# A change to a kernel

A Trainium2 kernel in Tile for eight cores. Each change is traced through the code before it is run; then its result is given, and at the end why.

## The inputs

From the reference program:

~~~python
kernel_name = 'mk_decoder_preln_d1_seqx_r4_af5845'
~~~

The reference program's inputs, by name, type and shape, before any split over the cores:

~~~text
x: bfloat16 [8, 112, 1024]
ctx_4096: bfloat16 [8, 375, 1024]
L0_attn_W_in: bfloat16 [4096, 1024]
L0_attn_conv_w: bfloat16 [2048, 4]
L0_attn_conv_b: bfloat16 [2048]
L0_attn_W_x: bfloat16 [96, 2048]
L0_attn_W_dt: bfloat16 [2048, 64]
L0_attn_b_dt: bfloat16 [2048]
L0_attn_A_log: bfloat16 [2048, 16]
L0_attn_D: bfloat16 [2048]
L0_attn_W_out: bfloat16 [1024, 2048]
L0_ffn_router_weight: bfloat16 [64, 1024]
L0_ffn_router_bias: bfloat16 [64]
L0_ffn_expert_bias: bfloat16 [64, 1024]
~~~

## The kernel

This version passes the check below.

~~~python
import concourse.bass as bass
import concourse.tile as tile
from concourse import mybir
from concourse.masks import make_identity
BF = mybir.dt.bfloat16
F32 = mybir.dt.float32
A = mybir.AluOpType
ACT = mybir.ActivationFunctionType
AX = mybir.AxisListType
ET = mybir.EngineType
RG = [list(range(8))]
ALL = ("core_a", "core_b", "hbm")
L = 112
H = 1024
N = 16
LK = 375
GR = [(0, 2), (2, 3), (5, 3)]
def input_shard_spec():
    return {
        "ctx_4096": (ALL, None, None),
        "L0_attn_conv_w": (ALL, None),
        "L0_attn_conv_b": (ALL,),
        "L0_attn_W_x": (None, ALL),
        "L0_attn_W_dt": (ALL, None),
        "L0_attn_b_dt": (ALL,),
        "L0_attn_A_log": (ALL, None),
        "L0_attn_D": (ALL,),
        "L0_attn_W_out": (None, ALL),
    }
def kernel(tc, ins, outs):
    nc = tc.nc
    with (
        tc.sbuf_pool(name="const", bufs=1) as cp,
        tc.sbuf_pool(name="work", bufs=2) as wp,
        tc.sbuf_pool(name="big", bufs=1) as bigp,
        tc.psum_pool(name="pm", bufs=2) as pm,
        tc.psum_pool(name="py", bufs=2) as py,
        tc.psum_pool(name="pb", bufs=2) as pb,
        tc.tile_pool(name="dram", bufs=1, space=bass.MemoryType.DRAM) as dp,
        tc.manual_schedule(engines={ET.Activation, ET.PE, ET.DVE, ET.Pool, ET.SP}),
    ):
        body(tc, nc, ins, outs[0], cp, wp, bigp, pm, py, pb, dp)
def body(tc, nc, ins, out, cp, wp, bigp, pm, py, pb, dp):
    x, ctx = ins["x"], ins["ctx_4096"]
    W_in, W_x, W_dt, W_out = (ins["L0_attn_" + k] for k in ("W_in", "W_x", "W_dt", "W_out"))
    V, P, T, SY = nc.vector, nc.gpsimd, nc.tensor, nc.sync
    S = nc.scalar
    pid = SY.partition_id()
    def mt(shape, dt, name):
        return pm.tile(shape, dt, tag="m", name=name)
    def bt(shape, dt, name):
        return pb.tile(shape, dt, tag="b", name=name)
    def yt(shape, dt, name):
        return py.tile(shape, dt, tag="y", name=name)
    def flat(ap):
        return ap.rearrange("p a b -> p (a b)")
    xl = [wp.tile([L, N * L], BF, tag="bd", name="xl%d" % b, bufs=6)[:, 0:H] for b in range(5)]
    for b in range(2):
        S.dma_start(out=xl[b], in_=x[b, :, :])
    S.preload_act_table_set("natural_log_exp_and_others")
    wraw = bigp.tile([128, 4, H], BF, name="wraw", offset=22528)
    for i, off in enumerate((0, 128)):
        SY.dma_start(out=wraw[:, i, :], in_=W_in[bass.ds(pid * 256 + off, 128), :])
    wx = cp.tile([96, 256], BF, name="wx")
    SY.dma_start(out=wx[:], in_=W_x[:, :])
    for b in range(2, 5):
        SY.dma_start(out=xl[b], in_=x[b, :, :])
    wdt = cp.tile([128, 2, 64], BF, name="wdt")
    SY.dma_start(out=wdt[:], in_=W_dt[:, :].rearrange("(c p) r -> p c r", p=128))
    xown = cp.tile([L, H], BF, name="xown")
    SY.dma_start(out=xown[:], in_=x[bass.ds(pid, 1), :, :].rearrange("b l h -> (b l) h"))
    hTa = wp.tile([128, 5, 8 * L], BF, tag="da", name="hTa", bufs=3)
    worw = wp.tile([128, 8, 256], BF, tag="da", name="worw", bufs=3)
    for i, off in enumerate((2048, 2176)):
        SY.dma_start(out=wraw[:, 2 + i, :], in_=W_in[bass.ds(pid * 256 + off, 128), :])
    SY.dma_start(out=worw[:], in_=W_out[:, :].rearrange("(c p) d -> p c d", p=128))
    ident = cp.tile([128, 128], BF, name="ident")
    make_identity(nc, ident[:])
    mhalf = cp.tile([128, 1], F32, name="mhalf")
    V.memset(mhalf[:], -0.5)
    ones = cp.tile([1, 336], BF, name="ones")
    V.memset(ones[:], 1.0)
    eps6 = cp.tile([128, 1], F32, name="eps6")
    V.memset(eps6[:], 1e-6)
    eps5 = cp.tile([128, 1], F32, name="eps5")
    V.memset(eps5[:], 1e-5)
    alog = cp.tile([128, 2, N], BF, name="alog")
    P.dma_start(out=alog[:], in_=ins["L0_attn_A_log"][:, :].rearrange("(c p) n -> p c n", p=128))
    cw = cp.tile([128, 2, 4], BF, name="cw")
    P.dma_start(out=cw[:], in_=ins["L0_attn_conv_w"][:, :].rearrange("(c p) k -> p c k", p=128))
    cb = cp.tile([128, 2], BF, name="cb")
    P.dma_start(out=cb[:], in_=ins["L0_attn_conv_b"][:].rearrange("(c p) -> p c", p=128))
    dvec = cp.tile([128, 2], BF, name="dvec")
    P.dma_start(out=dvec[:], in_=ins["L0_attn_D"][:].rearrange("(c p) -> p c", p=128))
    bdt = cp.tile([1, 256], BF, name="bdt")
    P.dma_start(out=bdt[:], in_=ins["L0_attn_b_dt"][:].unsqueeze(0))
    xpad = cp.tile([128, 2, 8, 115], BF, name="xpad")
    V.memset(xpad[:, :, :, 0:3], 0.0)
    G = cp.tile([96, 96], BF, name="G")
    cdiag = cp.tile([128, 2, 4, 128], BF, name="cdiag")
    ddiag = cp.tile([128, 2, 128], BF, name="ddiag")
    aneg = cp.tile([128, 2, N], F32, name="aneg")
    dvf = cp.tile([128, 2], F32, name="dvf")
    cbf = cp.tile([128, 2], F32, name="cbf")
    hT = bigp.tile([128, 8, 8 * L], BF, name="hT", offset=0)
    hTv = hT[:].rearrange("p b (k l) -> p b k l", k=8)
    winT = bigp.tile([128, 8, 512], BF, name="winT", offset=14336)
    wxT = cp.tile([128, 2, 96], BF, name="wxT")
    wdtT = cp.tile([64, 256], BF, name="wdtT")
    u = cp.tile([128, 2, 8, L], BF, name="u")
    sg = cp.tile([128, 2, 8, L], BF, name="sg")
    ysb = [cp.tile([128, 8, L], BF, name="ysb%d" % c) for c in range(2)]
    yall = [cp.tile([128, 8, L], BF, name="yall%d" % c) for c in range(2)]
    cscr = dp.tile([8, N, L], BF, name="cscr")
    bscr = [dp.tile([L, N * L], BF, name="bscr%d" % i) for i in range(3)]
    def win_part(c, eng):
        pt = bt([128, 8, 128], BF, "wtp%d" % c)
        for k in range(8):
            T.transpose(pt[:, k, :], wraw[:, c, k * 128 : (k + 1) * 128], ident[:])
        if eng is V:
            V.tensor_copy(winT[:, :, c * 128 : (c + 1) * 128], pt[:])
        else:
            S.copy(winT[:, :, c * 128 : (c + 1) * 128], pt[:])
    def stats(src, name):
        st = wp.tile([128, 2, 6], F32, tag="st", name=name)
        n = src.shape[0]
        for j in range(2):
            V.bn_stats(st[0:n, j, :], src[:, j * 512 : (j + 1) * 512])
        mv = wp.tile([128, 2], F32, tag="mv", name=name + "mv", bufs=3)
        V.bn_aggr(mv[0:n, :], st[0:n].rearrange("p a b -> p (a b)"))
        return mv
    def rstd_of(mv, name):
        ve = wp.tile([L, 1], F32, tag="ve", name=name + "e")
        V.tensor_scalar(ve[:], mv[0:L, 1:2], 1e-5, None, A.add)
        r = wp.tile([L, 1], F32, tag="rs", name=name, bufs=3)
        P.tensor_tensor(r[:], ve[:], mhalf[0:L, 0:1], A.pow)
        return r
    def h_transpose(h, pt):
        for k in range(8):
            T.transpose(pt[:, k, :], h[:, k * 128 : (k + 1) * 128], ident[0:L, 0:L])
    zz = cp.tile([128, 512], BF, name="zz")
    V.memset(zz[:], 0.0)
    def warm(n, cols):
        t = bt([128, 512], F32, "warm")
        for i in range(n):
            T.matmul(t[:, 0:cols], zz[:, 0:128], zz[:, 0:cols], start=True, stop=True)
    sv = {}
    def proj(ps, col, rhs, n):
        for k in range(8):
            T.matmul(ps, winT[:, k, col * 128 : (col + 1) * 128], rhs(k), start=(k == 0), stop=(k == 7))
    def rhs_of(gi):
        b0, nb = GR[gi]
        if gi < 2:
            return lambda k: hTav[:, b0 : b0 + nb, k, :]
        return lambda k: hTv[:, b0 : b0 + nb, k, :]
    def u_proj(gi, c, evac):
        u_mm(gi, c)
        u_ev(gi, c, evac)
    def u_mm(gi, c):
        b0, nb = GR[gi]
        ps = (mt if gi == 2 else yt)([128, nb, L], F32, "xp")
        proj(ps[:], c, rhs_of(gi), nb * L)
        sv["xp%d" % c] = ps
    def u_ev(gi, c, evac):
        b0, nb = GR[gi]
        ps = sv["xp%d" % c]
        dst = xpad[:, c, b0 : b0 + nb, 3:115]
        if evac is V:
            V.tensor_copy(dst, ps[:])
        else:
            S.copy(dst, ps[:])
    def u_conv(gi, c, fn):
        b0, nb = GR[gi]
        pc = mt([128, nb, L], F32, "cv")
        for j in range(4):
            T.matmul(pc[:], cdiag[:, c, j, :], xpad[:, c, b0 : b0 + nb, j : j + L], start=(j == 0), stop=(j == 3))
        if fn is None:
            sv["cv%d" % c] = pc
        else:
            S.activation(u[:, c, b0 : b0 + nb, :], pc[:], fn, bias=cbf[:, c : c + 1])
    ssm = [None, None, None]
    def head_x(gi, eng=None):
        b0, nb = GR[gi]
        px = mt([96, nb * L], F32, "ssmp")
        for c in range(2):
            T.matmul(px[:], wxT[:, c, :], flat(u[:, c, b0 : b0 + nb, :]), start=(c == 0), stop=(c == 1))
        sm = wp.tile([96, nb * L], BF, tag="smine", name="smine")
        (S.copy if eng is None else eng.tensor_copy)(sm[:], px[:])
        every = wp.tile([96, 8, nb * L], BF, tag="ssm", name="ssm%d" % gi)
        with tc.collective(replica_groups=RG, shared_outs=[every[:]], sems=1, stream="x%d" % (gi % 2)) as cc:
            (rs,) = cc.sems
            inc = cc.remote_dma_broadcast_einops(every[:], sm[:], remote_sem=rs, repeat="R p f -> S p R f")
            cc.wait_inc(rs, inc, acquire=[every[:]])
        ssm[gi] = every
    def rstd(mv, eng):
        r = wp.tile([L, 1], F32, tag="rs", name="lnr", bufs=3)
        if eng is S:
            S.activation(r[:], mv[0:L, 1:2], ACT.Ln, bias=eps5[0:L, :])
            S.activation(r[:], r[:], ACT.Exp, scale=-0.5)
            return r
        ve = wp.tile([L, 1], F32, tag="ve", name="lnre")
        V.tensor_scalar(ve[:], mv[0:L, 1:2], 1e-5, None, A.add)
        P.tensor_tensor(r[:], ve[:], mhalf[0:L, 0:1], A.pow)
        return r
    def normed(src, mv, r):
        h = wp.tile([L, H], BF, tag="h", name="h", bufs=3)
        V.tensor_scalar(h[:], src, mv[0:L, 0:1], r[:], A.subtract, A.mult)
        return h
    hTav = hTa[:].rearrange("p b (k l) -> p b k l", k=8)
    def h_tr(h, b, full):
        pt = mt([128, 8, L], BF, "hlp")
        h_transpose(h, pt)
        if full:
            S.copy(hTav[:, b, :, :], pt[:])
        else:
            S.copy(hTav[:, b, 0:4, :], pt[:, 0:4, :])
            V.tensor_copy(hTav[:, b, 4:8, :], pt[:, 4:8, :])
    P.memset(G[:], 0.0)
    P.memset(G[0:64, 0:64], 1.0 / 64.0)
    P.memset(G[0:96, 64:96], 1.0 / 16.0)
    for lo, base, cm in ((64, -64, 1), (64, 79, -1), (80, -80, 1)):
        P.affine_select(
            G[:, lo : lo + 16], G[:, lo : lo + 16], pattern=[[0, 16]], compare_op=A.is_ge, fill=0.0, base=base,
            channel_multiplier=cm,
        )
    P.tensor_copy(cbf[:], cb[:])
    cwf = cp.tile([128, 2, 4], F32, name="cwf")
    P.tensor_copy(cwf[:], cw[:])
    P.tensor_copy(dvf[:], dvec[:])
    def mk_cdiag(c):
        for j in range(4):
            V.tensor_scalar(cdiag[:, c, j, :], ident[:], cwf[:, c, j : j + 1], None, A.mult)
    bdiag = {}
    dt_ready = set()
    cbc = {}
    dts = [None] * 3
    dtuTs = [None] * 3
    def st0(gi):
        b0, nb = GR[gi]
        px = (bt if gi == 0 else mt)([96, nb * L], F32, "px")
        for r in range(8):
            T.matmul(px[:], ident[0:96, 0:96], ssm[gi][:, r, :], start=(r == 0), stop=(r == 7))
        sq = wp.tile([96, nb * L], BF, tag="sq", name="sq")
        S.activation(sq[:], px[:], ACT.Square)
        sv["px"], sv["sq"] = px, sq
    def st1p(gi):
        b0, nb = GR[gi]
        pv = (bt if gi == 0 else mt)([96, nb * L], F32, "pvar")
        T.matmul(pv[:], G[:], sv["sq"][:], start=True, stop=True)
        sv["pv"] = pv
    def st1a(gi):
        b0, nb = GR[gi]
        pv = sv["pv"]
        rs = wp.tile([96, nb * L], F32, tag="rms", name="rms", bufs=1)
        S.activation(rs[:], pv[:], ACT.Ln, bias=eps6[0:96, :])
        S.activation(rs[:], rs[:], ACT.Exp, scale=-0.5)
        sv["rs"] = rs
    def st1b(gi):
        b0, nb = GR[gi]
        rs = sv["rs"]
        nT = wp.tile([96, 3, L], BF, tag="nT", name="nT")
        V.tensor_tensor(flat(nT[:, 0:nb, :]), sv["px"][:], rs[:], A.mult)
        sv["nT"] = nT
        dts[gi] = wp.tile([128, 2, 3, L], F32, tag="dt", name="dt%d" % gi)
        dtuTs[gi] = wp.tile([L, 2, 3, 128], BF, tag="dtuT", name="dtuT%d" % gi)
    def st2(gi):
        b0, nb = GR[gi]
        nT = sv["nT"]
        SY.dma_start(out=cscr[b0 : b0 + nb, :, :].rearrange("b n l -> n b l"), in_=nT[80:96, 0:nb, :])
        if gi > 0:
            for bb in range(nb):
                full = bscr[bb][:, :]
                d = bass.AP(full.tensor, full.offset, [[L, N], [N * L + 1, L], [1, 1]])
                with nc.allow_non_contiguous_dma("diag"):
                    SY.dma_start(out=d, in_=nT[64:80, bb, :].unsqueeze(2))
        for bb in range(nb):
            b = b0 + bb
            cbt = wp.tile([128, N * L], BF, tag="cbc", name="cbc%d" % b, bufs=6)
            sv["spl"] = SY.dma_start(out=cbt[:], in_=cscr[b, :, :].rearrange("n l -> (n l)").partition_broadcast(128)).ins
            cbc[b] = cbt
            bd = wp.tile([L, N * L], BF, tag="bd", name="bd%d" % b, bufs=6)
            if gi > 0:
                SY.dma_start(out=bd[:], in_=bscr[bb][:, :])
            bdiag[b] = bd
    def b_local():
        pt = yt([L, 2, 96], BF, "btok")
        for bb in range(2):
            T.transpose(pt[:, bb, :], sv["nT"][:, bb, :], ident[0:96, 0:96])
        bt1 = wp.tile([L, 2, N], BF, tag="bt1", name="bt1", bufs=1)
        S.copy(bt1[:], pt[:, :, 64:80])
        for bb in range(2):
            P.affine_select(
                bdiag[bb][:].rearrange("p (n l) -> p n l", n=N), bt1[:, bb, :].unsqueeze(2).broadcast_to([L, N, L]),
                pattern=[[0, N], [-1, L]], compare_op=A.is_equal, fill=0.0, base=0, channel_multiplier=1,
            )
    def st3(gi, c, tag=None):
        b0, nb = GR[gi]
        pd = (tag or mt)([128, nb * L], F32, "dtp")
        T.matmul(pd[:], wdtT[:, c * 128 : (c + 1) * 128], flat(sv["nT"][0:64, 0:nb, :]), start=True, stop=False)
        T.matmul(pd[:], bdt[0:1, c * 128 : (c + 1) * 128], ones[0:1, 0 : nb * L], start=False, stop=True)
        sv["pd%d" % c] = pd
    def st3a(gi, c):
        nb = GR[gi][1]
        e = wp.tile([128, nb * L], F32, tag="spe", name="spe")
        S.activation(e[:], sv["pd%d" % c][:], ACT.Exp)
        S.activation(e[:], e[:], ACT.Ln, bias=1.0)
        sv["e%d" % c] = e
    def st4(gi, c):
        b0, nb = GR[gi]
        dv = flat(dts[gi][:, c, 0:nb, :])
        V.scalar_tensor_tensor(dv, sv["pd%d" % c][:], 30.0, sv["e%d" % c][:], A.max, A.min)
        du = wp.tile([128, 3, L], BF, tag="du", name="du")
        V.tensor_tensor(flat(du[:, 0:nb, :]), dv, flat(u[:, c, b0 : b0 + nb, :]), A.mult)
        sv["du%d" % c] = du
        dt_ready.add((gi, c))
    def st5(gi, c, eng=None):
        b0, nb = GR[gi]
        pu = (mt if gi else yt)([L, nb, 128], BF, "dup")
        for bb in range(nb):
            T.transpose(pu[:, bb, :], sv["du%d" % c][:, bb, :], ident[:])
        (S.copy if eng is None else eng.tensor_copy)(dtuTs[gi][:, c, 0:nb, :], pu[:])
    gp = {}
    def gate_half(c, q, hh):
        if hh == 0:
            gp[(c, q)] = mt([128, 4, L], F32, "gp")
        ps = gp[(c, q)]
        for k in range(4 * hh, 4 * hh + 4):
            T.matmul(
                ps[:], winT[:, k, (2 + c) * 128 : (3 + c) * 128], hTv[:, 4 * q : 4 * q + 4, k, :],
                start=(k == 0), stop=(k == 7),
            )
    def silu_win(aps):
        S.preload_act_table_set("silu_and_others")
        if aps is None:
            for c in range(2):
                S.activation(u[:, c, 5:8, :], sv["cv%d" % c][:], ACT.Silu, bias=cbf[:, c : c + 1])
        for ap in aps or []:
            v = ap.rearrange("p c b l -> p c (b l)")
            S.activation(v, v, ACT.Silu)
        S.preload_act_table_set("natural_log_exp_and_others")
    def win_part_late(c):
        pt = mt([128, 8, 128], BF, "wtp%d" % c)
        for k in range(8):
            T.transpose(pt[:, k, :], wraw[:, c, k * 128 : (k + 1) * 128], ident[:])
        V.tensor_copy(winT[:, :, c * 128 : (c + 1) * 128], pt[:])
    def late_gate(c):
        yo = flat(ysb[c][:, 0:5, :])
        V.tensor_tensor(yo, yo, flat(sg[:, c, 0:5, :]), A.mult)
    womine = cp.tile([128, 2, H], BF, name="womine")
    def wout_tr(c):
        pt = mt([128, 8, 128], BF, "wop")
        for k in range(8):
            T.transpose(pt[:, k, :], worw[:, k, c * 128 : (c + 1) * 128], ident[:])
        V.tensor_copy(womine[:, c, :], flat(pt[:]))
    woT = bigp.tile([128, 8, 2 * H], BF, name="woT", offset=0)
    def wout_send():
        with tc.collective(replica_groups=RG, shared_outs=[woT[:]], sems=1, stream="h") as cc:
            (rs,) = cc.sems
            inc = cc.remote_dma_broadcast_einops(
                woT[:], womine[:].rearrange("p c h -> p (c h)"), remote_sem=rs, repeat="R p f -> S p R f",
            )
            cc.wait_inc(rs, inc, acquire=[woT[:]])
    cx = cp.tile([128, 3, H], BF, name="cx")
    rw = cp.tile([64, H], BF, name="rw")
    eb = cp.tile([64, H], BF, name="eb")
    rbb = cp.tile([L, 64], BF, name="rbb")
    ctxT = cp.tile([128, 8, LK], BF, name="ctxT")
    rwT = cp.tile([128, 8, 64], BF, name="rwT")
    KC = (128, 128, 119)
    def ctx_load():
        SY.dma_start(out=cx[:, 0:2, :], in_=ctx[0, 0:256, :].rearrange("(c p) h -> p c h", p=128))
        SY.dma_start(out=cx[0:119, 2, :], in_=ctx[0, 256:375, :])
        SY.dma_start(out=rw[:], in_=ins["L0_ffn_router_weight"][:, :])
        SY.dma_start(out=eb[:], in_=ins["L0_ffn_expert_bias"][:, :])
        SY.dma_start(out=rbb[:], in_=ins["L0_ffn_router_bias"][:].partition_broadcast(L))
    nones = cp.tile([128, 128], BF, name="nones")
    cen = {}
    def center_mm(t, n, name):
        pc = mt([128, n], F32, name)
        for k in range(8):
            T.matmul(pc[:], nones[:], t[:, k, :], start=(k == 0), stop=(k == 7))
        cen[name] = [t, n, pc]
    def center_ev(name):
        t, n, pc = cen[name]
        cm = cp.tile([128, n], BF, name=name + "m")
        S.copy(cm[:], pc[:])
        cen[name].append(cm)
    def center_fin(name):
        t, n, pc, cm = cen[name]
        V.tensor_tensor(t[:], t[:], cm[:].unsqueeze(1).broadcast_to([128, 8, n]), A.add)
    cxp = {}
    def ctx_mm(k):
        cxp[k] = mt([128, 2, 384], BF, "cxp")
        for i in range(2):
            for r, n in enumerate(KC):
                T.transpose(
                    cxp[k][:, i, r * 128 : r * 128 + n], cx[0:n, r, (k + i) * 128 : (k + i + 1) * 128], ident[0:n, 0:n]
                )
    def ctx_ev(k):
        S.copy(ctxT[:, k : k + 2, :], cxp[k][:, :, 0:LK])
    def rw_mm():
        cxp["rw"] = mt([128, 8, 64], BF, "rwp")
        for k in range(8):
            T.transpose(cxp["rw"][:, k, :], rw[:, k * 128 : (k + 1) * 128], ident[0:64, 0:64])
    def rw_ev():
        S.copy(rwT[:], cxp["rw"][:])
    zt = wp.tile([L, N * L], BF, tag="bd", name="zt", bufs=6)
    V.memset(zt[:], 0.0)
    V.memset(nones[:], -1.0 / 1024.0)
    def ev_h(b, pt, eng):
        (S.copy if eng is S else V.tensor_copy)(hTav[:, b, :, :], pt[:])
    def tr_h(h, b):
        pt = mt([128, 8, L], BF, "hlp")
        h_transpose(h, pt)
        return pt
    warm(12, 512)
    mv0 = stats(xl[0], "ln0")
    r0 = rstd(mv0, S)
    S.activation(aneg[:], alog[:], ACT.Exp)
    mv1 = stats(xl[1], "ln1")
    r1_ = rstd(mv1, S)
    h0 = normed(xl[0], mv0, r0)
    win_part(0, S)
    h1 = normed(xl[1], mv1, r1_)
    pt0 = tr_h(h0, 0)
    ev_h(0, pt0, S)
    pt1 = tr_h(h1, 1)
    mk_cdiag(0)
    ev_h(1, pt1, V)
    win_part(1, S)
    mv2 = stats(xl[2], "ln2")
    r2 = rstd(mv2, P)
    S.preload_act_table_set("silu_and_others")
    u_mm(0, 0)
    pt = bt([128, 2, 96], BF, "wxp")
    for c in range(2):
        T.transpose(pt[:, c, :], wx[:, c * 128 : (c + 1) * 128], ident[0:96, 0:96])
    u_ev(0, 0, S)
    S.copy(wxT[:], pt[:])
    mv3_ = stats(xl[3], "ln3")
    r3_ = rstd(mv3_, P)
    u_mm(0, 1)
    u_ev(0, 1, S)
    h2 = normed(xl[2], mv2, r2)
    u_conv(0, 0, ACT.Silu)
    mk_cdiag(1)
    u_conv(0, 1, ACT.Silu)
    pt2 = tr_h(h2, 2)
    mv4 = stats(xl[4], "ln4")
    r4 = rstd(mv4, P)
    head_x(0)
    ev_h(2, pt2, S)
    h3 = normed(xl[3], mv3_, r3_)
    pt3 = tr_h(h3, 3)
    ev_h(3, pt3, S)
    h4 = normed(xl[4], mv4, r4)
    pt4 = tr_h(h4, 4)
    warm(4, 256)
    ev_h(4, pt4, V)
    mvo = stats(xown[:], "lno")
    ro = rstd(mvo, P)
    u_mm(1, 0)
    u_ev(1, 0, S)
    u_mm(1, 1)
    u_ev(1, 1, S)
    st0(0)
    ho = normed(xown[:], mvo, ro)
    V.tensor_scalar(aneg[:], aneg[:], -1.0, None, A.mult)
    u_conv(1, 0, ACT.Silu)
    st1p(0)
    u_conv(1, 1, ACT.Silu)
    S.preload_act_table_set("natural_log_exp_and_others")
    pt = mt([128, 8, L], BF, "hop")
    h_transpose(ho, pt)
    mine = wp.tile([128, 8 * L], BF, tag="mm", name="hmine", bufs=3)
    V.tensor_copy(mine[:], flat(pt[:]))
    st1a(0)
    head_x(1, V)
    pt = mt([64, 2, 128], BF, "wdp")
    for c in range(2):
        T.transpose(pt[:, c, :], wdt[:, c, :], ident[:])
    V.tensor_copy(wdtT[:], pt[:].rearrange("p c d -> p (c d)"))
    for c in range(2):
        V.tensor_scalar(ddiag[:, c, :], ident[:], dvf[:, c : c + 1], None, A.mult)
    win_part_late(2)
    st1b(0)
    st2(0)
    st3(0, 0)
    st3a(0, 0)
    b_local()
    win_part_late(3)
    st4(0, 0)
    st5(0, 0, V)
    st3(0, 1)
    wout_tr(0)
    wout_tr(1)
    with tc.collective(replica_groups=RG, shared_outs=[hT[:]], sems=1, stream="h") as cc:
        (rs_,) = cc.sems
        inc = cc.remote_dma_broadcast_einops(hT[:], mine[:], remote_sem=rs_, repeat="R p f -> S p R f")
        cc.wait_inc(rs_, inc, acquire=[hT[:]])
    for i in range(3):
        SY.dma_start(out=bscr[i][:, :], in_=zt[:])
    U = [(gi, c, hf) for gi in range(3) for c in range(2) for hf in range(2)]
    SL = [(j, bb) for j, (gi, c, hf) in enumerate(U) for bb in range(GR[gi][1])]
    das = {}
    dbs = {}
    mms = {}
    yps = {}
    def exp1(j, i):
        gi, c, hf = U[j]
        nb = GR[gi][1]
        if i == 0:
            das[j] = wp.tile([128, 3, 8, L], F32, tag="da", name="da%d" % j, bufs=3)
            P.memset(das[j][:, 0:nb, :, 0:1], 0.0)
        n = hf * 8 + i
        S.activation(
            das[j][:, 0:nb, i, 1:L], dts[gi][:, c, 0:nb, 1:L], ACT.Exp, scale=aneg[:, c, n : n + 1]
        )
    def dbu(s):
        j, bb = SL[s]
        gi, c, hf = U[j]
        b = GR[gi][0] + bb
        db = bt([128, 1024], F32, "dbu")
        o = hf * 896
        lt = dtuTs[gi][:, c, bb, :]
        T.matmul(db[:, 0:512], lt, bdiag[b][:, o : o + 512], start=True, stop=True)
        T.matmul(db[:, 512:896], lt, bdiag[b][:, o + 512 : o + 896], start=True, stop=True)
        dbs[s] = db
    def scan(s):
        j, bb = SL[s]
        t = wp.tile([128, 8, L], BF, tag="s", name="s", bufs=3)
        V.tensor_tensor_scan(flat(t[:]), flat(das[j][:, bb, :, :]), dbs.pop(s)[:, 0:896], 0.0, A.mult, A.add)
        return t
    def mult(s, t, eng):
        j, bb = SL[s]
        gi, c, hf = U[j]
        b = GR[gi][0] + bb
        m = wp.tile([128, 8, L], BF, tag="mm", name="mm", bufs=3)
        eng.tensor_tensor(flat(m[:]), flat(t[:]), cbc[b][:, hf * 896 : hf * 896 + 896], A.mult)
        mms[s] = m
    def nsum(s):
        j, bb = SL[s]
        gi, c, hf = U[j]
        b0, nb = GR[gi]
        if (gi, c) not in yps:
            yps[(gi, c)] = yt([128, 3, L], F32, "yp")
            T.matmul(
                flat(yps[(gi, c)][:, 0:nb, :]), ddiag[:, c, :], flat(u[:, c, b0 : b0 + nb, :]), start=True, stop=False
            )
        yp = yps[(gi, c)]
        m = mms.pop(s)
        last = hf == 1 and bb == nb - 1
        for n in range(8):
            T.matmul(yp[:, bb, :], ident[:], m[:, n, :], start=False, stop=(last and n == 7))
        return (gi, c) if last else None
    def gating(gi, c):
        b0, nb = GR[gi]
        yo = flat(ysb[c][:, b0 : b0 + nb, :])
        yp = flat(yps[(gi, c)][:, 0:nb, :])
        if gi < 2:
            V.tensor_copy(yo, yp)
        else:
            V.tensor_tensor(yo, yp, flat(sg[:, c, b0 : b0 + nb, :]), A.mult)
    def send_y(c):
        with tc.collective(replica_groups=RG, shared_outs=[yall[c][:]], sems=1, stream="x%d" % c) as cc:
            (rs,) = cc.sems
            inc = cc.remote_dma_broadcast_einops(yall[c][:], ysb[c][:], remote_sem=rs, rearrange="R p S f -> S p R f")
            cc.wait_inc(rs, inc, acquire=[yall[c][:]])
    EQ = [(j, i) for j in range(12) for i in range(8)]
    ep = [0]
    def emit_exps(n, maxj):
        for _ in range(n):
            if ep[0] >= len(EQ):
                return
            j, i = EQ[ep[0]]
            if j > maxj or U[j][0:2] not in dt_ready:
                return
            exp1(j, i)
            ep[0] += 1
    emit_exps(8, 0)
    dbu(0)
    st3a(0, 1)
    emit_exps(4, 1)
    x1p = []
    def wout_c0(hh):
        t = mt([L, 512], F32, "x1p%d" % hh)
        x1p.append(t)
        T.matmul(t[:], ident[0:L, 0:L], xown[:, hh * 512 : hh * 512 + 512], start=True, stop=False)
        for r in range(8):
            T.matmul(t[:], yall[0][:, r, :], woT[:, r, hh * 512 : hh * 512 + 512], start=False, stop=False)
    gev = lambda c, q: S.copy(sg[:, c, 4 * q : 4 * q + 4, :], gp[(c, q)][:])
    bg = {
        0: [lambda: st0(1), lambda: st4(0, 1)],
        1: [lambda: st5(0, 1), lambda: st1p(1), lambda: st1a(1)],
        2: [lambda: st1b(1), lambda: st2(1)],
        3: [lambda: st3(1, 0), lambda: st3a(1, 0)],
        4: [lambda: st4(1, 0), lambda: st3(1, 1)],
        5: [lambda: st5(1, 0), lambda: st3a(1, 1), lambda: u_mm(2, 0)],
        6: [lambda: st4(1, 1), lambda: u_ev(2, 0, S), ctx_load],
        7: [lambda: st5(1, 1), lambda: u_mm(2, 1)],
        8: [lambda: u_ev(2, 1, S), lambda: u_conv(2, 0, None)],
        9: [lambda: u_conv(2, 1, None)],
        10: [lambda: silu_win(None), lambda: gate_half(0, 0, 0)],
        11: [lambda: head_x(2), lambda: gate_half(0, 0, 1)],
        12: [lambda: gev(0, 0)],
        13: [lambda: st0(2)],
        14: [lambda: st1p(2), lambda: st1a(2)],
        15: [lambda: st1b(2), lambda: st2(2), lambda: st3(2, 0), lambda: st3a(2, 0)],
        16: [lambda: st4(2, 0), lambda: st3(2, 1)],
        17: [lambda: st5(2, 0), lambda: st3a(2, 1), lambda: gate_half(1, 0, 0)],
        18: [lambda: st4(2, 1), lambda: gate_half(1, 0, 1)],
        19: [lambda: st5(2, 1), lambda: gev(1, 0), lambda: gate_half(0, 1, 0)],
        20: [lambda: gate_half(0, 1, 1)],
        21: [lambda: gev(0, 1), lambda: gate_half(1, 1, 0)],
        22: [lambda: gate_half(1, 1, 1), wout_send],
        23: [lambda: gev(1, 1), lambda: silu_win([sg[:]])],
        24: [lambda: ctx_mm(0)],
        25: [lambda: ctx_ev(0), lambda: ctx_mm(2)],
        26: [lambda: ctx_ev(2), lambda: ctx_mm(4), lambda: late_gate(0)],
        27: [lambda: ctx_ev(4), lambda: ctx_mm(6)],
        28: [lambda: ctx_ev(6), rw_mm, lambda: late_gate(1)],
        29: [rw_ev, lambda: center_mm(ctxT, LK, "cxm")],
        30: [lambda: center_ev("cxm"), lambda: center_mm(rwT, 64, "rwm")],
        31: [lambda: center_ev("rwm"), lambda: wout_c0(0)],
    }
    pend = []
    ready_gate = []
    NS = len(SL)
    for s in range(NS):
        j = SL[s][0]
        gi = U[j][0]
        t = scan(s)
        mult(s, t, V if s == NS - 1 else P)
        if s + 1 < NS:
            dbu(s + 1)
        for g in ready_gate:
            gating(*g)
            if g == (2, 0):
                send_y(0)
        ready_gate = []
        if s >= 2:
            g = nsum(s - 2)
            if g:
                ready_gate.append(g)
        emit_exps(4 if gi == 0 else 3, j + 2)
        for f in bg.get(s, []):
            f()
        if s == NS - 1:
            pass
    for s in (NS - 2, NS - 1):
        g = nsum(s)
        if g:
            ready_gate.append(g)
    for g in ready_gate:
        gating(*g)
    send_y(1)
    wout_c0(1)
    center_fin("cxm")
    center_fin("rwm")
    for hh in range(2):
        for r in range(8):
            T.matmul(
                x1p[hh][:], yall[1][:, r, :], woT[:, r, H + hh * 512 : H + hh * 512 + 512], start=False, stop=(r == 7)
            )
    def psum_T(name):
        q = wp.tile([L, H], BF, tag="h", name=name, bufs=3)
        st = wp.tile([128, 2, 6], F32, tag="st", name=name + "st")
        S.copy(q[:, 0:512], x1p[0][:])
        V.bn_stats(st[0:L, 0, :], x1p[0][:])
        V.tensor_copy(q[:, 512:1024], x1p[1][:])
        qT = wp.tile([128, 8, L], BF, tag="mm", name=name + "T", bufs=3)
        pt = bt([128, 8, L], BF, name + "p")
        for k in range(8):
            T.transpose(pt[:, k, :], q[:, k * 128 : (k + 1) * 128], ident[0:L, 0:L])
        S.copy(qT[:, 0:4, :], pt[:, 0:4, :])
        V.bn_stats(st[0:L, 1, :], x1p[1][:])
        V.tensor_copy(qT[:, 4:8, :], pt[:, 4:8, :])
        mv = wp.tile([128, 2], F32, tag="mv", name=name + "mv", bufs=3)
        V.bn_aggr(mv[0:L, :], st[0:L].rearrange("p a b -> p (a b)"))
        return qT, mv, rstd_of(mv, name + "r")
    qT, mv1, r1 = psum_T("q")
    pq = bt([L, LK], F32, "qk")
    for k in range(8):
        T.matmul(pq[:], qT[:, k, :], ctxT[:, k, :], start=(k == 0), stop=(k == 7))
    nmx = cp.tile([L, 1], F32, name="nmx")
    V.reduce_max(nmx[:], pq[:], axis=AX.X)
    V.tensor_scalar(nmx[:], nmx[:], r1[:], -1.0, A.mult, A.mult)
    ex = cp.tile([L, 384], BF, name="ex")
    esum = cp.tile([L, 1], F32, name="esum")
    S.activation(ex[:, 0:LK], pq[:], ACT.Exp, bias=nmx[:], scale=r1[:], accum_out=esum[:])
    einv = cp.tile([L, 1], F32, name="einv")
    V.reciprocal(einv[:], esum[:])
    V.tensor_scalar(ex[:, 0:LK], ex[:, 0:LK], einv[:], None, A.mult)
    pe = bt([128, 3, L], BF, "exp")
    for r, n in enumerate(KC):
        T.transpose(pe[0:n, r, :], ex[:, r * 128 : r * 128 + n], ident[0:L, 0:L])
    eT = cp.tile([128, 3, L], BF, name="eT")
    S.copy(eT[:, 0:2, :], pe[:, 0:2, :])
    V.tensor_copy(eT[0:119, 2, :], pe[0:119, 2, :])
    for hh in range(2):
        for r, n in enumerate(KC):
            T.matmul(
                x1p[hh][:], eT[0:n, r, :], cx[0:n, r, hh * 512 : hh * 512 + 512], start=False, stop=(r == 2),
                skip_group_check=True,
            )
    fT, mv3, r3 = psum_T("f")
    pl = yt([L, 64], F32, "lg")
    for k in range(8):
        T.matmul(pl[:], fT[:, k, :], rwT[:, k, :], start=(k == 0), stop=(k == 7))
    lg = cp.tile([L, 64], F32, name="lgs")
    V.scalar_tensor_tensor(lg[:], pl[:], r3[:], rbb[:], A.mult, A.add)
    m8 = cp.tile([L, 8], F32, name="m8")
    V.max(m8[:], lg[:])
    nm = cp.tile([L, 1], F32, name="nm")
    V.tensor_scalar(nm[:], m8[:, 0:1], -1.0, None, A.mult)
    el = cp.tile([L, 64], F32, name="el")
    lsum = cp.tile([L, 1], F32, name="lsum")
    S.activation(el[:], lg[:], ACT.Exp, bias=nm[:], accum_out=lsum[:])
    lrep = cp.tile([L, 64], F32, name="lrep")
    V.match_replace(lrep[:], m8[:], lg[:], -1e30)
    wd = cp.tile([L, 64], F32, name="wd")
    ws = cp.tile([L, 1], F32, name="ws")
    V.scalar_tensor_tensor(wd[:], lrep[:], -1e29, el[:], A.is_le, A.mult, accum_out=ws[:])
    linv = cp.tile([L, 1], F32, name="linv")
    V.reciprocal(linv[:], lsum[:])
    wn = cp.tile([L, 64], BF, name="wn")
    V.tensor_scalar(wn[:], wd[:], linv[:], None, A.mult)
    pw = yt([64, L], BF, "wTp")
    T.transpose(pw[:], wn[:], ident[0:L, 0:L])
    wT = cp.tile([64, L], BF, name="wT")
    S.copy(wT[:], pw[:])
    s1 = cp.tile([L, 1], F32, name="s1")
    s2 = cp.tile([L, 1], F32, name="s2")
    V.tensor_scalar(s1[:], ws[:], linv[:], r3[:], A.mult, A.mult)
    V.tensor_scalar(s2[:], s1[:], mv3[0:L, 0:1], -1.0, A.mult, A.mult)
    V.tensor_scalar(s1[:], s1[:], 1.0, None, A.add)
    po = bt([L, H], F32, "bm")
    x2 = wp.tile([L, 2, 512], F32, tag="da", name="x2", bufs=3)
    S.activation(x2[:, 1, :], x1p[1][:], ACT.Identity, bias=s2[:], scale=s1[:])
    for hh in range(2):
        T.matmul(po[:, hh * 512 : hh * 512 + 512], wT[:], eb[:, hh * 512 : hh * 512 + 512], start=True, stop=True)
    V.tensor_scalar(x2[:, 0, :], x1p[0][:], s1[:], s2[:], A.mult, A.add)
    for hh in range(2):
        ob = wp.tile([L, 512], BF, tag="ob", name="ob%d" % hh)
        V.tensor_tensor(ob[:], x2[:, hh, :], po[:, hh * 512 : hh * 512 + 512], A.add)
        og = bigp.tile([L, 8, 512], BF, name="og%d" % hh, offset=8192 * hh)
        with tc.collective(replica_groups=RG, shared_outs=[og[:]], sems=1, stream="x%d" % hh) as cc:
            (rs,) = cc.sems
            inc = cc.remote_dma_broadcast_einops(og[:], ob[:], remote_sem=rs, repeat="R p f -> S p R f")
            cc.wait_inc(rs, inc, acquire=[og[:]])
        SY.dma_start(out=out[:, :, hh * 512 : hh * 512 + 512].rearrange("b l h -> l b h"), in_=og[:])
~~~

## The check

Each version is built for the chip and then run in the instruction-level simulator with its race detector on. The run must end, and the outputs must be finite and agree with the reference within bounds. A version can fail by a data race, a semaphore race, a deadlock, NaN or inf, wrong values, a read of memory that it has not written, or a refusal by the build. The simulator fills memory that was never written with NaN and refuses most reads of bytes that still belong to an earlier tile. Tile gives a tile its slot at its first write; tiles of one tag take their slots in the order in which the code first writes them, while other ready work may be reordered; a deadlock over slots is found when the kernel is built.

## Change 1, to the kernel above

~~~diff
--- before.py
+++ after.py
@@ -331,10 +331,12 @@
             )
     def silu_win(aps):
         S.preload_act_table_set("silu_and_others")
-        if aps is None:
+        if isinstance(aps, int):
+            b0, nb = GR[aps]
             for c in range(2):
-                S.activation(u[:, c, 5:8, :], sv["cv%d" % c][:], ACT.Silu, bias=cbf[:, c : c + 1])
-        for ap in aps or []:
+                S.activation(u[:, c, b0 : b0 + nb, :], sv["cv%d" % c][:], ACT.Silu, bias=cbf[:, c : c + 1])
+            aps = []
+        for ap in aps:
             v = ap.rearrange("p c b l -> p c (b l)")
             S.activation(v, v, ACT.Silu)
         S.preload_act_table_set("natural_log_exp_and_others")
@@ -348,10 +350,12 @@
         V.tensor_tensor(yo, yo, flat(sg[:, c, 0:5, :]), A.mult)
     womine = cp.tile([128, 2, H], BF, name="womine")
     def wout_tr(c):
-        pt = mt([128, 8, 128], BF, "wop")
+        pt = yt([128, 8, 128], BF, "wop")
         for k in range(8):
             T.transpose(pt[:, k, :], worw[:, k, c * 128 : (c + 1) * 128], ident[:])
-        V.tensor_copy(womine[:, c, :], flat(pt[:]))
+        sv["wop"] = pt
+    def wout_ev(c):
+        V.tensor_copy(womine[:, c, :], flat(sv["wop"][:]))
     woT = bigp.tile([128, 8, 2 * H], BF, name="woT", offset=0)
     def wout_send():
         with tc.collective(replica_groups=RG, shared_outs=[woT[:]], sems=1, stream="h") as cc:
@@ -427,6 +431,7 @@
     pt1 = tr_h(h1, 1)
     mk_cdiag(0)
     ev_h(1, pt1, V)
+    mk_cdiag(1)
     win_part(1, S)
     mv2 = stats(xl[2], "ln2")
     r2 = rstd(mv2, P)
@@ -443,57 +448,49 @@
     u_ev(0, 1, S)
     h2 = normed(xl[2], mv2, r2)
     u_conv(0, 0, ACT.Silu)
-    mk_cdiag(1)
     u_conv(0, 1, ACT.Silu)
     pt2 = tr_h(h2, 2)
     mv4 = stats(xl[4], "ln4")
     r4 = rstd(mv4, P)
     head_x(0)
+    S.preload_act_table_set("natural_log_exp_and_others")
     ev_h(2, pt2, S)
     h3 = normed(xl[3], mv3_, r3_)
     pt3 = tr_h(h3, 3)
     ev_h(3, pt3, S)
     h4 = normed(xl[4], mv4, r4)
     pt4 = tr_h(h4, 4)
+    pt = mt([64, 2, 128], BF, "wdp")
+    for c in range(2):
+        T.transpose(pt[:, c, :], wdt[:, c, :], ident[:])
     warm(4, 256)
     ev_h(4, pt4, V)
+    V.tensor_copy(wdtT[:], pt[:].rearrange("p c d -> p (c d)"))
+    V.tensor_scalar(aneg[:], aneg[:], -1.0, None, A.mult)
     mvo = stats(xown[:], "lno")
     ro = rstd(mvo, P)
+    st0(0)
+    st1p(0)
+    st1a(0)
     u_mm(1, 0)
-    u_ev(1, 0, S)
+    st1b(0)
+    st2(0)
+    u_ev(1, 0, V)
+    st3(0, 0, yt)
+    b_local()
+    st3a(0, 0)
+    ho = normed(xown[:], mvo, ro)
+    st4(0, 0)
+    st5(0, 0, V)
+    st3(0, 1)
     u_mm(1, 1)
-    u_ev(1, 1, S)
-    st0(0)
-    ho = normed(xown[:], mvo, ro)
-    V.tensor_scalar(aneg[:], aneg[:], -1.0, None, A.mult)
-    u_conv(1, 0, ACT.Silu)
-    st1p(0)
-    u_conv(1, 1, ACT.Silu)
-    S.preload_act_table_set("natural_log_exp_and_others")
-    pt = mt([128, 8, L], BF, "hop")
+    pt = bt([128, 8, L], BF, "hop")
     h_transpose(ho, pt)
     mine = wp.tile([128, 8 * L], BF, tag="mm", name="hmine", bufs=3)
     V.tensor_copy(mine[:], flat(pt[:]))
-    st1a(0)
-    head_x(1, V)
-    pt = mt([64, 2, 128], BF, "wdp")
-    for c in range(2):
-        T.transpose(pt[:, c, :], wdt[:, c, :], ident[:])
-    V.tensor_copy(wdtT[:], pt[:].rearrange("p c d -> p (c d)"))
+    u_ev(1, 1, V)
     for c in range(2):
         V.tensor_scalar(ddiag[:, c, :], ident[:], dvf[:, c : c + 1], None, A.mult)
-    win_part_late(2)
-    st1b(0)
-    st2(0)
-    st3(0, 0)
-    st3a(0, 0)
-    b_local()
-    win_part_late(3)
-    st4(0, 0)
-    st5(0, 0, V)
-    st3(0, 1)
-    wout_tr(0)
-    wout_tr(1)
     with tc.collective(replica_groups=RG, shared_outs=[hT[:]], sems=1, stream="h") as cc:
         (rs_,) = cc.sems
         inc = cc.remote_dma_broadcast_einops(hT[:], mine[:], remote_sem=rs_, repeat="R p f -> S p R f")
@@ -580,7 +577,10 @@
     emit_exps(8, 0)
     dbu(0)
     st3a(0, 1)
-    emit_exps(4, 1)
+    wout_tr(0)
+    win_part_late(2)
+    emit_exps(8, 1)
+    E = lambda n: (lambda: emit_exps(n, 11))
     x1p = []
     def wout_c0(hh):
         t = mt([L, 512], F32, "x1p%d" % hh)
@@ -590,19 +590,19 @@
             T.matmul(t[:], yall[0][:, r, :], woT[:, r, hh * 512 : hh * 512 + 512], start=False, stop=False)
     gev = lambda c, q: S.copy(sg[:, c, 4 * q : 4 * q + 4, :], gp[(c, q)][:])
     bg = {
-        0: [lambda: st0(1), lambda: st4(0, 1)],
-        1: [lambda: st5(0, 1), lambda: st1p(1), lambda: st1a(1)],
-        2: [lambda: st1b(1), lambda: st2(1)],
-        3: [lambda: st3(1, 0), lambda: st3a(1, 0)],
-        4: [lambda: st4(1, 0), lambda: st3(1, 1)],
-        5: [lambda: st5(1, 0), lambda: st3a(1, 1), lambda: u_mm(2, 0)],
-        6: [lambda: st4(1, 1), lambda: u_ev(2, 0, S), ctx_load],
-        7: [lambda: st5(1, 1), lambda: u_mm(2, 1)],
-        8: [lambda: u_ev(2, 1, S), lambda: u_conv(2, 0, None)],
-        9: [lambda: u_conv(2, 1, None)],
-        10: [lambda: silu_win(None), lambda: gate_half(0, 0, 0)],
-        11: [lambda: head_x(2), lambda: gate_half(0, 0, 1)],
-        12: [lambda: gev(0, 0)],
+        0: [lambda: st4(0, 1), lambda: wout_ev(0), lambda: wout_tr(1), lambda: u_conv(1, 0, None)],
+        1: [lambda: wout_ev(1), lambda: st5(0, 1, V), lambda: u_conv(1, 1, None)],
+        2: [lambda: silu_win(1), E(4), lambda: u_mm(2, 0)],
+        3: [lambda: head_x(1), E(4), lambda: u_ev(2, 0, V), lambda: win_part_late(3)],
+        4: [E(3), lambda: st0(1), E(3), lambda: st1p(1), lambda: st1a(1)],
+        5: [lambda: st1b(1), lambda: st2(1), lambda: st3(1, 0), E(2), lambda: st3a(1, 0)],
+        6: [lambda: st4(1, 0), E(4), lambda: st3(1, 1), lambda: st3a(1, 1)],
+        7: [E(4), lambda: u_mm(2, 1), ctx_load],
+        8: [lambda: st4(1, 1), lambda: u_ev(2, 1, S), E(3)],
+        9: [lambda: st5(1, 1), E(3), lambda: u_conv(2, 0, None), lambda: u_conv(2, 1, None)],
+        10: [E(3), lambda: silu_win(2), lambda: gate_half(0, 0, 0)],
+        11: [E(3), lambda: head_x(2), lambda: gate_half(0, 0, 1)],
+        12: [E(3), lambda: gev(0, 0)],
         13: [lambda: st0(2)],
         14: [lambda: st1p(2), lambda: st1a(2)],
         15: [lambda: st1b(2), lambda: st2(2), lambda: st3(2, 0), lambda: st3a(2, 0)],
@@ -631,6 +631,8 @@
         gi = U[j][0]
         t = scan(s)
         mult(s, t, V if s == NS - 1 else P)
+        if s == 7:
+            st5(1, 0)
         if s + 1 < NS:
             dbu(s + 1)
         for g in ready_gate:
@@ -642,7 +644,8 @@
             g = nsum(s - 2)
             if g:
                 ready_gate.append(g)
-        emit_exps(4 if gi == 0 else 3, j + 2)
+        if s >= 13:
+            emit_exps(3, j + 2)
         for f in bg.get(s, []):
             f()
         if s == NS - 1:
~~~

### Trace

1. Hunks in order.
 - `silu_win`: takes a group index and evacuates `cv0`/`cv1` into `u[:, c, b0:b0+nb]`.
 - `wout_tr`: PSUM tag m becomes y; the copy is split off as `wout_ev` through `sv["wop"]`.
 - `mk_cdiag(1)` moves earlier (twice touched).
 - Prelude: Ln/Exp table preload after `head_x(0)`; `wdp`, `aneg` negation and the prelude's part of the chain st0..st5 of group 0 move up; `u_ev(1,*)` to V; `st3(0,0,yt)`; `hop` in tag b; group 1 convs, `head_x(1)`, `win_part_late(2/3)` and `wout_tr` leave it.
 - Pre-loop: `wout_tr(0)`, `win_part_late(2)`, `emit_exps(8, 1)`, helper `E`.
 - `bg[0..12]` rewritten (tags m, y, da, ssm).
 - Loop: `st5(1, 0)` at s=7 before `dbu(8)`; automatic exps only from s=13.

2. Names and callers. `silu_win` is called with 1, 2 and `[sg[:]]`; the int path sets `aps = []`. GR[1]=(2,3), GR[2]=(5,3), so `u[:, c, 2:5]` and `5:8` match cv tiles [128,3,112]. `sv["cv*"]` is set at s=0/1, read at s=2, set again at s=9, read at s=10. `sv["wop"]`: tr(0) pre-loop, ev(0) s=0, tr(1) s=0 after it, ev(1) s=1. No stale name.

3. Tag y, two slots (one bank each; `wop` [128,8,128] BF is 2048 bytes). First writes: xp(0,0), xp(0,1), xp(1,0), dtp(0,0), btok, dup(0,0), xp(1,1), wop0, wop1, dup(0,1), yp(0,0), yp(0,1).
 - dtp needs one of the earlier xp tiles, both copied by S.
 - btok needs xp(1,0): `u_ev(1, 0, V)` stands before it. V reaches that after `st1b(0)`, which needs only S's `st1a(0)` and px.
 - dup needs dtp (last read `st4(0, 0)`, printed before) or btok (S copy in `b_local`).
 - xp(1,1) needs the other of dtp and btok; wop0 needs dup; wop1 needs xp(1,1), copied by `u_ev(1, 1, V)`.
 - dup(0,1) at s=1 needs wop0: `wout_ev(0)` at s=0. yp(0,0) at s=2 (`nsum(0)`) needs wop1: `wout_ev(1)` opens s=1.
 Each last reader is earlier in code; no cycle.

4. Tag b: warm, px, pvar, hop, dbu0, dbu1. hop needs px, last read by `st1b(0)`, or pvar, read by `st1a(0)`; dbu0 needs the other; dbu1 needs hop, copied to `mine`. All earlier. Closed.

5. Tag m, two slots. pt4, wdp (both copied by V), dtp(0,1) live until `st4(0, 1)` at s=0; win2 takes the other slot and is copied at once. cv0 (s=0) comes after `st4(0, 1)`, cv1 (s=1) after win2. xp0 at s=2 follows `silu_win(1)`; ssmp at s=3 takes the other; win3 follows `u_ev(2, 0, V)`. px s=4, pvar s=4 (win3 copied), pd0 s=5 after `st1b(1)`, pd1 s=6 after `st1a(1)`, dup(1,0) s=7 after `st4(1, 0)`.

6. Then `u_mm(2, 1)` at s=7 is written while pd1 is still to be read by `st4(1, 1)` at s=8. Does PE lock up? dup(1,0) is copied by S just before, at `st5(1, 0)`, and frees its slot. Even if slots went strictly in turn, V's `st4(1, 1)` needs only `scan(8)` first, whose `dbu(8)` is on PE before `u_mm(2, 1)`. No cycle. Later: dup(1,1) s=9, cv0 and cv1 s=9 after `u_ev(2, 1, S)` and the dup copy; gp s=10 after `silu_win(2)`; ssmp s=11. Closed.

7. Tag da, three slots: worw, hTa, da0, then da1 at `emit_exps(8, 1)`, now before `wout_tr(1)` reads worw at s=0. Does the Pool memset of da1 stall for ever? hTa is free, since its last reader `u_mm(1, 1)` is earlier. If instead da1 had to have worw's slot, Pool would wait for PE's `wout_tr(1)`, preceded there by `dbu(1)`, which needs `b_local`'s selects, dup(0,0) and hop, none behind that memset. PE gets through. da2's first write is at s=2, after both releases.

8. Exp counts, since the automatic emission is gone below s=13. Pre-loop ep=16 (j 0 and 1, both of dt (0,0)). s=2: 20, s=3: 24 (j2 whole, `scan(4)`). s=4: 30, s=5: 32 (j3 whole, `scan(6)`). s=6: 36 and s=7: 40; j4 needs (1,0) in `dt_ready`, added by `st4(1, 0)` first in bg[6]; `scan(8)` finds da4 whole. s=8: 43, s=9: 46, s=10: 49 (j5 whole; `scan(11)`). s=11: 52, s=12: 55, s=13: 58 (j6 whole; `scan(14)`); j6 needs (1,1), set at s=8. s=15: 64 (`scan(17)`). At s=16 emission stops, as (2,0) is set later in that trip; s=17..19 bring 73, so j8 is whole for `scan(20)`. s=22: 82 (`scan(23)`), s=24: 88 (`scan(26)`), s=27: 96 (`scan(29)`). No scan reads unwritten das.

9. Slots of das: da3 first written at s=4 (da0 last scanned s=1), da4 s=6 (da1, s=3), da5 s=8 (da2, s=5), da6 s=10 (da3, s=7), da7 s=13 (da4, s=10), da8 s=17 (da5, s=13), da9 s=19, da10 s=22, da11 s=25. All behind their releases.

10. Operands of dbu. `dbu(4)` at s=3 reads dtuT0 c=1, written by `st5(0, 1, V)` at s=1. `dbu(8)` at s=7 reads dtuT1 c=0: the inserted `st5(1, 0)` is directly above it, with `du0` from s=6. bdiag[2] comes from `st2(1)` at s=5, after the bscr zero fills. `dbu(14)` at s=13 uses `st5(1, 1)` of s=9. Good.

11. u for group 1: written at s=2, read by `head_x(1)` s=3, `st4(1, *)` s=6/8, `nsum(8)` s=10. winT columns: 2 pre-loop, 3 at s=3; `gate_half` first at s=10 and 17. wraw is overlaid by woT only at s=22. wdtT and negated aneg precede `st3(0, 0)` and the first exp.

12. Activation tables. The Trainium skill's ScalarE page warns that a function missing from the active set gives wrong results silently. Silu of group 0 precedes the new preload; Ln/Exp follow it; copies are filler in every set. Square of `st0(0)` now runs in the natural-log set, the set `st0(1)` already used in the loop. `silu_win(1)` loads silu and restores. Values stay.

13. Other tags: ho takes an h slot last read before; ro and mvo are held with no newer rs or mv tile until ho. spe, du, nT (bufs 2) have readers before the third writer. `sv["nT"]` of group 0 is last used by `st3(0, 1)`, before `st1b(1)`. rms has one slot: read by `st1b(0)` well before s=4.

14. Collectives. `head_x(1)` on stream x1 now follows the hT exchange on "h"; all cores keep one order, and hT's send depends on `mine`, which needs only local x. PE's `u_mm(2, 0)` at s=2 waits on hT, which no core sends after s=2. ssm1 is a fresh slot. No cross-core cycle. `V.tensor_copy` from PSUM to bf16 SBUF and the P operations stay legal; no SBUF growth of note.

15. Weighing: no fault was found. The riskiest accesses are da1's early first write, closed by hTa's release at `u_mm(1, 1)`, and `dbu(8)`, closed by the inserted `st5(1, 0)`. The forecast is a pass, with residual doubt over slot handling by the builder.

Verdict before the run: it passes the check (chance of passing: 87 in 100).

### Result

The version passed the check.

## Why change 1 passed

A near version read memory that it had not written, or went out of bounds:

~~~text
concourse.bass_interp.WorkerFailure: Worker process crashed during simulation: 1 (exit code 1), 2 (exit code 1), 3 (exit code 1), 4 (exit code 1), 5 (exit code 1), 6 (exit code 1), 7 (exit code 1), 8 (exit code 1)
Worker 1 raised RuntimeError: Attempt to read data for sbuf tensor dtuT1_739 (id: 123) accessed memory that's uninitialized
(The other workers' errors are in this exception's `raised`, and on stderr.)
~~~

From that version to this one:

~~~diff
--- before.py
+++ after.py
@@ -598,5 +598,5 @@
         5: [lambda: st1b(1), lambda: st2(1), lambda: st3(1, 0), E(2), lambda: st3a(1, 0)],
         6: [lambda: st4(1, 0), E(4), lambda: st3(1, 1), lambda: st3a(1, 1)],
-        7: [lambda: st5(1, 0), E(4), lambda: u_mm(2, 1), ctx_load],
+        7: [E(4), lambda: u_mm(2, 1), ctx_load],
         8: [lambda: st4(1, 1), lambda: u_ev(2, 1, S), E(3)],
         9: [lambda: st5(1, 1), E(3), lambda: u_conv(2, 0, None), lambda: u_conv(2, 1, None)],
@@ -632,4 +632,6 @@
         t = scan(s)
         mult(s, t, V if s == NS - 1 else P)
+        if s == 7:
+            st5(1, 0)
         if s + 1 < NS:
             dbu(s + 1)
~~~

The near version broke at group 1's first use of `dtuTs[1]`. `SL` gives two slices to each of units 0 to 3, so slice 8 opens unit 4, which is `(1, 0, 0)`. `dbu(8)` is therefore issued in trip s=7, by `dbu(s + 1)`, and its matmul takes `dtuTs[gi][:, c, bb, :]` as the stationary operand. The loop runs `dbu(s + 1)` before the `bg` entries of the same trip.

Here `if s == 7:` with `st5(1, 0)` stands directly above `dbu(s + 1)`. The transposes of `du0`, made by `st4(1, 0)` at s=6, and the copy into `dtuTs[1]` thus precede the read in program order, and Tile orders the read after that write.

The near version kept `st5(1, 0)` first in `bg[7]`, after `dbu(8)`. No earlier line had written c=0 of that tile, so the dependency tracking had no write to wait for. The message names `dtuT1_739` as read uninitialized. It does not name the reader, but only `dbu` reads that tile, and `dbu(8)` is the only such read that the near version issues before `st5(1, 0)`. The kernel before the change had `st5(1, 0)` in `bg[5]`, two trips earlier.

The deciding rule comes from the code's order, and the message confirms it.

On a chip. No chip run of this version is shown, and a pass in the simulator leaves that open.

The trace in hindsight. The forecast was right. Step 10 decided it: `dbu(8)` runs at s=7 and "the inserted `st5(1, 0)` is directly above it". Step 8 closed the companion risk; recounting gives 40 exponentials after s=7, so da4 is whole for `scan(8)`, and 96 at s=27.

No step's conclusion is false here. Step 14's "needs only local x" holds for the data of `mine` alone: the `hop` transposes follow `st0(0)` on PE, and step 4 has `hop` wait for px or pvar, so the hT send also waits for the exchange of `head_x(0)`. That adds no cycle, since the send of `head_x(0)` comes before the hT exchange on every core and waits for nothing of it.

Steps 6 and 7 did not know how the builder hands out slots and tested both choices. The pass settles for this build that the m, y and da slots do not deadlock, but not which slot was chosen.

To carry over. When a software-pipelined loop's background work is moved to a later trip, find the trip that issues the first prefetching reader, here `dbu(s + 1)`, and check the order inside that trip as well as the trip number.
